# A change to a kernel

A Trainium2 kernel in raw Bass. Each change is traced through the code before it is run; then its result is given, and at the end why.

## The inputs

From the reference program:

~~~python
kernel_name = 'mk_recurrent_d2_jaxref_r8_55c615'
~~~

The reference program's inputs, by name, type and shape:

~~~text
L0_attn_x: float32 [1, 2048, 128]
L0_attn_w_dw: float32 [128, 3]
L0_attn_w_pw: float32 [128, 128]
L0_attn_w_qkv: float32 [384, 128]
L0_attn_w_o: float32 [128, 128]
L0_attn_w_gate: float32 [128, 128]
L0_attn_b_gate: float32 [128]
L0_attn_ln_g: float32 [128]
L0_attn_ln_b: float32 [128]
L0_attn_w_moe_gate: float32 [4, 128]
L0_attn_w1: float32 [4, 512, 128]
L0_attn_b1: float32 [4, 512]
L0_attn_w2: float32 [4, 128, 512]
L0_attn_b2: float32 [4, 128]
L0_ffn_Wg: float32 [128, 16]
L0_ffn_W1: float32 [16, 128, 256]
L0_ffn_b1: float32 [16, 256]
L0_ffn_W2: float32 [16, 256, 128]
L0_ffn_b2: float32 [16, 128]
L1_attn_qkv: float32 [128, 3, 16, 64]
L1_attn_q_bias: float32 [16, 64]
L1_attn_positional: float32 [32, 16, 64]
L1_attn_out_kernel: float32 [1024, 128]
L1_attn_out_bias: float32 [128]
L1_ffn_W_r: float32 [128, 128]
L1_ffn_W_k: float32 [128, 128]
L1_ffn_W_v: float32 [128, 128]
L1_ffn_mu_r: float32 [128]
L1_ffn_mu_k: float32 [128]
~~~

## The kernel

This version passes the check below. Parts that the changes do not touch are left out, as marked.

~~~python
from contextlib import ExitStack
import numpy as np
import concourse.bass as bass
from concourse import mybir
F32 = mybir.dt.float32
BF16 = mybir.dt.bfloat16
F16 = mybir.dt.float16
ACT = mybir.ActivationFunctionType
ALU = mybir.AluOpType
AX_X = mybir.AxisListType.X
AX_XY = mybir.AxisListType.XY
P = 128
T = 2048
D = 128
NT = T // P
CW = 512
NC = T // CW
# ... lines 18 to 104 left out
def layernorm(dve, step, s_ln, s_sqrt, tok, stats, mv, vare, std, rstd, newt):
# ... lines 106 to 111 left out
    dve.tensor_scalar(vare[:], mv[:, :, 1], EPS, None, ALU.add).then_inc(s_ln, 1)
    dve.wait_ge(s_sqrt, 1)
    step(dve.reciprocal(rstd[:], std[:]))
    step(dve.tensor_tensor(newt[:], rstd[:], rstd[:], ALU.mult))
    step(dve.tensor_tensor(newt[:], newt[:], vare[:], ALU.mult))
# ... lines 117 to 120 left out
def mixer0(nc, dram, keep, t0):
# ... lines 122 to 124 left out
    with ExitStack() as ctx:
# ... lines 126 to 130 left out
        vare, std, newt, nmr = (sb(n + "0", [P, NT]) for n in ("vare", "std", "newt", "nmr"))
# ... lines 132 to 161 left out
        s_ln, s_sqrt, s_norm = sem("ln_var0"), sem("ln_sqrt0"), sem("ln_ready0")
# ... lines 163 to 241 left out
        def _(pe):
# ... lines 243 to 267 left out
            def spin(k, times):
                begin(k)
                for _ in range(times):
                    pe.matmul(bank(k)[:], sel[:, 0, :], sel[:, 0:TPC, :].rearrange("p m d -> p (m d)"), start=True, stop=True)
            def finish(c, m):
                if m == 4:
                    if c == NC - 1:
                        spin(("R", c), 2)
# ... lines 276 to 281 left out
                elif m == 6:
                    if c == NC - 1:
                        spin(("O", c), 1)
# ... lines 285 to 342 left out
            def beat(u, c, m, coming, going):
                if u == SC * (NC - 1):
                    spin(("R", NC - 2), 2)
# ... lines 346 to 365 left out
            spin(("O", NC - 1), 3)
        @block.scalar
        def _(act):
# ... lines 369 to 410 left out
            def roots(k):
                r = slice(2 * TPC * k, 2 * TPC * (k + 1))
                act.wait_ge(s_ln, k + 1)
                act.activation(std[:, r], vare[:, r], ACT.Sqrt).then_inc(s_sqrt, 1)
# ... lines 415 to 431 left out
            def beat(u, c, m, coming, going):
# ... lines 433 to 448 left out
                elif HALVES_AT <= u < HALVES_AT + 2 * NC:
                    at = span((u - HALVES_AT) // 2)
                    if u % 2 == HALVES_AT % 2:
                        act.wait_ge(s_ln, 3)
                        act.activation(w1_high[:, at], w1_all[:, at], ACT.Copy, scale=scales[:, 0:1])
                    else:
                        act.activation(w1_all[:, at], w1_all[:, at], ACT.Copy, scale=scales[:, 0:1]).then_inc(s_sqrt, 1)
                elif u == UNITS + 5:
                    act.wait_ge(s_ln, 4)
                    act.activation(std[:, 0:EARLY], vare[:, 0:EARLY], ACT.Sqrt).then_inc(s_sqrt, 1)
            at_beats(beat)
        @block.gpsimd
        def _(pool):
# ... lines 462 to 490 left out
            def beat(u, c, m, coming, going):
# ... lines 492 to 498 left out
                if u == BOUND_AT + 2:
                    pool.wait_ge(s_ln, 3)
# ... lines 501 to 509 left out
        def _(dve):
# ... lines 511 to 582 left out
            def bound_scales():
                dve.wait_ge(s_rl, 1)
                step(dve.tensor_scalar(tops[:, 0:2], BOUND, 1e-30, None, ALU.max))
                dve.reciprocal(scales[:, 0:2], tops[:, 0:2]).then_inc(s_ln, 1)
# ... lines 587 to 589 left out
            def statistics_half(k):
# ... lines 591 to 599 left out
                dve.tensor_scalar(vare[:, r], mv[:, r, 1], EPS, None, ALU.add).then_inc(s_ln, 1)
                dve.wait_ge(s_sqrt, k + 1)
                step(dve.reciprocal(rstd[:, r], std[:, r]))
                step(dve.tensor_tensor(newt[:, r], rstd[:, r], rstd[:, r], ALU.mult))
                step(dve.tensor_tensor(newt[:, r], newt[:, r], vare[:, r], ALU.mult))
# ... lines 605 to 656 left out
            def early_variance():
                dve.tensor_scalar(vare[:, 0:EARLY], mv[:, 0:EARLY, 1], EPS, None, ALU.add).then_inc(s_ln, 1)
            def early_tiles():
                first = slice(0, EARLY)
                dve.wait_ge(s_sqrt, 3 + NC)
                step(dve.reciprocal(rstd[:, first], std[:, first]))
                step(dve.tensor_tensor(newt[:, first], rstd[:, first], rstd[:, first], ALU.mult))
                step(dve.tensor_tensor(newt[:, first], newt[:, first], vare[:, first], ALU.mult))
# ... lines 665 to 671 left out
            def beat(u, c, m, coming, going):
# ... lines 673 to 685 left out
                elif HALVES_AT + 2 <= u < HALVES_AT + 2 + 2 * NC and u % 2 == HALVES_AT % 2:
                    c = (u - HALVES_AT - 2) // 2
                    dve.wait_ge(s_sqrt, 3 + c)
# ... lines 689 to 708 left out
def experts0(nc, dram, keep, t0):
# ... lines 710 to 714 left out
    with ExitStack() as ctx:
# ... lines 716 to 720 left out
        vare, std, newt = (sb(n + "0b", [P, NT]) for n in ("vare", "std", "newt"))
# ... lines 722 to 747 left out
        s_ln, s_sqrt, s_hn = sem("ln_var0b"), sem("ln_sqrt0b"), sem("h_tiles")
# ... lines 749 to 1062 left out
        def _(act):
# ... lines 1064 to 1068 left out
            act.wait_ge(s_ln, 1)
            act.activation(std[:, EARLY:], vare[:, EARLY:], ACT.Sqrt).then_inc(s_sqrt, 1)
# ... lines 1071 to 1101 left out
            for n in range(len(GROUPS)):
# ... lines 1103 to 1114 left out
                elif n == ROUTED_AT + 1:
                    act.wait_ge(s_nsum, 1)
                    act.activation(ncol[:], R[0][:, 0:PAIRS], ACT.Sqrt).then_inc(s_nrt, 1)
# ... lines 1118 to 1127 left out
                elif n == ROUTED_AT + 4:
                    act.wait_ge(s_ln1, 1)
                    act.activation(std[:, 0:EARLY], vare[:, 0:EARLY], ACT.Sqrt).then_inc(s_root1, 1)
# ... lines 1131 to 1133 left out
                    act.activation(top[:], top2[:], ACT.Sqrt).then_inc(s_top, 1)
        @block.vector
        def _(dve):
# ... lines 1137 to 1188 left out
            dve.tensor_scalar(vare[:, late], mv[:, late, 1], EPS, None, ALU.add).then_inc(s_ln, 1)
            h_tiles(TPC, EARLY)
            dve.memset(counts[:], 0.0)
            dve.wait_ge(s_sqrt, 1)
            step(dve.reciprocal(rstd[:, late], std[:, late]))
            step(dve.tensor_tensor(newt[:, late], rstd[:, late], rstd[:, late], ALU.mult))
            step(dve.tensor_tensor(newt[:, late], newt[:, late], vare[:, late], ALU.mult))
# ... lines 1196 to 1303 left out
            def early_variance1():
                first = slice(0, EARLY)
                dve.tensor_scalar(vare[:, first], mv1[:, first, 1], EPS, None, ALU.add).then_inc(s_ln1, 1)
# ... lines 1307 to 1312 left out
            def early_norms1():
                first = slice(0, EARLY)
                dve.wait_ge(s_root1, 1)
                step(dve.reciprocal(rstd1[:, first], std[:, first]))
                step(dve.tensor_tensor(newt[:, first], rstd1[:, first], rstd1[:, first], ALU.mult))
                step(dve.tensor_tensor(newt[:, first], newt[:, first], vare[:, first], ALU.mult))
# ... lines 1319 to 1406 left out
def attention1(nc, dram, keep, out_dram):
# ... lines 1408 to 1413 left out
    with ExitStack() as ctx:
# ... lines 1415 to 1449 left out
        vare, std, newt = (sb(n + "1", [P, TPC]) for n in ("vare", "std", "newt"))
# ... lines 1451 to 1457 left out
        s_v, s_ln, s_sqrt, s_xn = sem("dve_step1"), sem("last_var1"), sem("last_sqrt1"), sem("xn_tiles1")
# ... lines 1459 to 1486 left out
        pro_items = [(kind, 0, c, bank.take()) for c in range(NC) for kind in ("pos", "q", "k")]
# ... lines 1488 to 1490 left out
        pro_all = pro_items + [x for a in sorted(pro_late) for x in pro_late[a] if x[3] is not None]
# ... lines 1492 to 1548 left out
        def _(sp):
# ... lines 1550 to 1579 left out
            def first_rows(c):
                staged([x[3] for x in pro_items if x[2] == c], 0)
# ... lines 1582 to 1708 left out
        def _(pe):
# ... lines 1710 to 1731 left out
                        ins = pe.matmul(out[:, at], xl[:, t], pair_w[:, 3, 0, :], start=False, stop=True)
                elif kind == "maxima":
                    pe.wait_ge(s_max, a_end(c) if ahead(p) else PRO_A + PER_A * p + {0: LEAD - NB, 1: LEAD, 2: LEAD + NB}[rel] + a_end(c))
                    ins = pe.transpose(out[0:TPC, 0:P], negm[:, rel % 2, TPC * c:TPC * (c + 1)], ident[:])
                elif kind == "turn":
                    pe.wait_ge(s_otok, 2 * NC * p + (NC + c + 2 if rel == 0 else 1))
                    for i in range(TPC):
                        ins = pe.transpose(out[:, i * P:(i + 1) * P], otok[:, TPC * c + i, :], ident[:])
                elif kind == "project":
                    _, b2, before2 = count(turn_tok, p)
                    pe.wait_ge(s_free[b2], before2 + 1)
                    w = wo[:, p + 1 + rel, :] if isinstance(p, int) else wo[:, bass.ds(p + (1 + rel), 1), :]
                    for i in range(TPC):
                        ins = pe.matmul(out[:, i * P:(i + 1) * P], oT[:, i * P:(i + 1) * P], w, start=True, stop=True)
                ins.then_inc(s_item, 1)
            def row_scores(h, a, g):
                i, cc = A_TILES[a]
                out = A[g % 2]
                diagonal = cc == i // TPC
                w = (i % TPC + 1) * P if diagonal else CW
                pe.matmul(out[:, 0:w], heads[h][QHI][0:RH, i * P:(i + 1) * P], heads[h][KHI][0:RH, cc * CW:cc * CW + w],
                          start=True, stop=True).then_inc(s_a, 1)
            def scores(h, c, j, n):
                r = max(0, j - TPC * c)
                w = CW - r * P
                out = S[n % 2]
                qh, ql, kh, kl = heads[h]
                q0, q1, k0, k1 = (c + 1) * CW - w, (c + 1) * CW, j * P, (j + 1) * P
                pe.matmul(out[:, 0:w], kh[0:KR, k0:k1], qh[0:KR, q0:q1], start=True, stop=False, skip_group_check=True)
                pe.matmul(out[:, 0:w], kl[0:RH, k0:k1], qh[0:RH, q0:q1], start=False, stop=False, skip_group_check=True)
                pe.matmul(out[:, 0:w], kh[0:RH, k0:k1], ql[0:RH, q0:q1], start=False, stop=True,
                          skip_group_check=True).then_inc(s_st, 1)
            def values(h, c, j, n):
                r = max(0, j - TPC * c)
                halved = n >= ALL - TPC * NC
                high = prob[:, n % PB, :].bitcast(BF16).rearrange("p (q e) -> p q e", e=2)
                for s in range(r, TPC):
                    cs = slice((s - r) * P, (s - r + 1) * P)
                    at = s * (HS + 1)
                    sums = A[0] if halved and s >= HALF else O[c % 2]
                    both, part = sums[:, at:at + HS + 1], sums[:, at:at + HS]
                    pe.matmul(both, high[:, cs, 1], vh[h][:, j, 0:HS + 1], start=(j == 0 and (s == 0 or halved and s == HALF)), stop=False,
                              skip_group_check=True)
                    pe.matmul(part, high[:, cs, 1], vh[h][:, j, HS + 1:VW], start=False, stop=False, skip_group_check=True)
                    ins = pe.matmul(both, plow[:, n % PB, cs], vh[h][:, j, 0:HS + 1], start=False, stop=j == TPC * c + s,
                                    skip_group_check=True)
                ins.then_inc(s_pv, 1)
            def turned_x(c):
                for i in range(TPC):
                    t = TPC * c + i
                    if t >= 2 * TPC:
                        pe.wait_ge(s_xn, t - 2 * TPC + 1)
                    ins = pe.transpose(TURNED[c][:, i * P:(i + 1) * P], early_xn[:, t, :] if c < 2 else xn[:, t, :], ident[:])
                ins.then_inc(s_turn, 1)
            def ffn(kind, c):
                n = ffn_number[(kind, c)]
                out = FFN[n % 4]
                if n == 0:
                    pe.wait_ge(s_pad, 1)
                    pe.wait_ge(s_xT, NC)
                    pe.wait_ge(s_mix, 1)
                if n >= 4:
                    pe.wait_ge(s_ffo, n - 3)
                if kind == "k_sum":
                    pe.matmul(out[:], w_mix[:, 1, 0, :], xT[:, 1 + c * CW:1 + (c + 1) * CW], start=True, stop=False)
                    ins = pe.matmul(out[:], w_mix[:, 1, 1, :], xT[:, c * CW:(c + 1) * CW], start=False, stop=True)
                elif kind == "r_sum":
                    for i in range(TPC):
                        t = c * CW + i * P
                        at = out[:, i * P:(i + 1) * P]
                        pe.matmul(at, xT[:, 1 + t:1 + t + P], w_mix[:, 0, 0, :], start=True, stop=False)
                        ins = pe.matmul(at, xT[:, t:t + P], w_mix[:, 0, 1, :], start=False, stop=True)
                else:
                    pe.wait_ge(s_kact, c + 1)
                    for i in range(TPC):
                        ins = pe.matmul(out[:, i * P:(i + 1) * P], kact[:, c % 2, i * P:(i + 1) * P], ffw[:, 2, :], start=True,
                                        stop=True)
                ins.then_inc(s_ff, 1)
            def spin(times):
                for _ in range(times):
# ... lines 1812 to 1824 stand in the diff
                if i % TPC == 0 and cc == 0:
                    pe.wait_ge(s_move[i // TPC], MOVES)
                if a >= 2:
                    pe.wait_ge(s_max, a - 1)
                row_scores(0, a, a)
                for (kind, rel, c, tok) in pro_late.get(a, ()):
                    if tok is None:
                        ffn(kind, c)
                    else:
                        item(kind, rel, c, tok, -1)
            def score_tile(p, n):
                h, (c, j) = n // NB, B_TILES[n % NB]
                if SLOTS * p + n >= 2:
                    pe.wait_ge(s_exp, SLOTS * p + n - 1)
                elif n == 0:
                    pe.wait_ge(s_ffo, len(ffn_order))
                if j == 0:
                    pe.wait_ge(s_mrow[c], 16 * (2 * p + h + 1))
                scores(h, c, j, n)
            def row_tile(p, n):
                rel, a = A_SLOTS[n]
                if p == PAIRS - 1 and rel == 2:
                    return
                i, cc = A_TILES[a]
                if i % TPC == 0 and cc == 0:
                    pe.wait_ge(s_move[i // TPC], 2 * MOVES * p + {0: MOVES, 1: 2 * MOVES, 2: 3 * MOVES}[rel])
                pe.wait_ge(s_max, PRO_A + PER_A * p + n - 1)
                row_scores(rel % 2, a, PRO_A + n)
            def slot_items(p, n):
                items = plan[p == PAIRS - 1]
                for (kind, rel, c, tok) in items[n]:
                    item(kind, rel, c, tok, p, turn_tok=turn_item(items, rel, c) if kind == "project" else None)
            def value_tile(p, m):
                h, (c, j) = m // NB, B_TILES[m % NB]
                if j == 0:
                    if 2 * NC * p + NC * h + c >= 2:
                        pe.wait_ge(s_otok, 2 * NC * p + NC * h + c)
                    if 2 * NC * p + NC * h + c == 2 * NC * PAIRS - 1:
                        pe.wait_ge(s_max, PRO_A + PER_A * (PAIRS - 1) + LEAD + NB)
                    if c == 0:
                        pe.wait_ge(s_mv[h], 16 * (p + 1))
                pe.wait_ge(s_low, SLOTS * p + m + 1)
                values(h, c, j, SLOTS * p + m)
            for n in range(0, ALL + DRAIN, 2):
                two = (n, n + 1)
                for k in two:
                    if k < ALL:
                        score_tile(*divmod(k, SLOTS))
                        row_tile(*divmod(k, SLOTS))
                        slot_items(*divmod(k, SLOTS))
                for k in two:
                    if k >= DRAIN:
                        value_tile(*divmod(k - DRAIN, SLOTS))
            for k in range(2):
                _, b, used = fin_turn[k]
                pe.wait_ge(s_free[b], used)
                pe.wait_ge(s_otok, 2 * NC * PAIRS + 1 + k)
                for i in range(HALF * k, HALF * (k + 1)):
                    ins = pe.transpose(M[b][:, i * P:(i + 1) * P], otok[:, TPC * (NC - 1) + i, :], ident[:])
                ins.then_inc(s_item, 1)
            for k in range(2):
                pe.wait_ge(s_free[fin_turn[k][1]], fin_turn[k][2] + 1)
                _, b, used = fin_project[k]
                pe.wait_ge(s_free[b], used)
                for i in range(HALF * k, HALF * (k + 1)):
                    ins = pe.matmul(M[b][:, i * P:(i + 1) * P], oT[:, i * P:(i + 1) * P], wo[:, PAIRS, :], start=True, stop=True)
                ins.then_inc(s_item, 1)
        @block.scalar
        def _(act):
            def item(kind, rel, c, tok, p, highs):
                it = max(p, 0) if isinstance(p, int) else p
                done, b, _ = count(tok, it)
                a0, a1 = c * CW, (c + 1) * CW
                if kind in ("pos", "project"):
                    return
                act.wait_ge(s_item, done)
                if kind in ("q", "k"):
                    if not ahead(p) and kind == "q":
                        act.wait_ge(s_move[c], 2 * MOVES * (p + 1))
                    if kind == "q":
                        act.activation(stage[QHI][:, a0:a1], M[b][:], ACT.Identity, bias=bq[:, p + 1:p + 2]).then_inc(s_high, 1)
                    else:
                        act.activation(stage[KHI][:, a0:a1], M[b][:], ACT.Copy).then_inc(s_high, 1)
                elif kind == "v":
                    if not ahead(p) and c == 0:
                        for h in (0, 1):
                            act.wait_ge(s_mv[h], 16 * (p + 1))
                    act.activation(stage_v[:, TPC * c:TPC * (c + 1), :, 0:HS],
                                   M[b][:].rearrange("p (n h d) -> p n h d", n=TPC, h=2), ACT.Copy).then_inc(s_high, 1)
                elif kind == "maxima":
                    if rel > 0:
                        act.wait_ge(s_mrow[c], 16 * (2 * p + rel))
                    act.activation(mrow[:, c, :], M[b][0:TPC, 0:P], ACT.Copy, scale=1.0 / M_UNIT).then_inc(s_free[b], 1)
                elif kind == "turn":
                    act.activation(oT[:], M[b][:], ACT.Copy).then_inc(s_free[b], 1)
            def high_x(c):
                act.wait_ge(s_turn, c + 1)
                act.activation(xh[:, c * CW:(c + 1) * CW], TURNED[c][:], ACT.Copy).then_inc(s_xh, 1)
            def full_x(c):
                act.wait_ge(s_xl, c + 1)
                act.activation(xT[:, 1 + c * CW:1 + (c + 1) * CW], TURNED[c][:], ACT.Copy).then_inc(s_xT, 1)
            def ffn(kind, c):
                n = ffn_number[(kind, c)]
                out = FFN[n % 4]
                act.wait_ge(s_ff, n + 1)
                if kind == "k_sum":
                    if c >= 1:
                        act.wait_ge(s_kact, c)
                    act.activation(krelu[:], out[:], ACT.Relu).then_inc(s_ffo, 1)
                    act.wait_ge(s_ffo, n + 1)
                    if c >= 2:
                        act.wait_ge(s_ff, ffn_number[("kv_sum", c - 2)] + 1)
                    act.activation(kact[:, c % 2, :], krelu[:], ACT.Square).then_inc(s_kact, 1)
                elif kind == "r_sum":
                    if c >= 2:
                        act.wait_ge(s_gate, c - 1)
                    act.activation(rsig[:, c % 2, :], out[:], ACT.Sigmoid).then_inc(s_ffo, 1)
                else:
                    if c >= 2:
                        act.wait_ge(s_gate, c - 1)
                    act.activation(kvs[:, c % 2, :], out[:], ACT.Copy).then_inc(s_ffo, 1)
            def late(a):
                for (kind, rel, c, tok) in pro_late.get(a, ()):
                    if tok is None:
                        ffn(kind, c)
                    else:
                        item(kind, rel, c, tok, -1, 0)
            high_x(0)
            for c in range(NC):
                if c + 1 < NC:
                    high_x(c + 1)
                for (kind, rel, c2, tok) in pro_items[3 * c:3 * c + 3]:
                    item(kind, rel, c2, tok, -1, 0)
                full_x(c)
                if c == 0:
                    act.wait_ge(s_ln, 1)
                    act.activation(std[:], vare[:], ACT.Sqrt).then_inc(s_sqrt, 1)
            for a in range(PRO_A):
                late(a)
            def exps(p, n):
                h, (c, j) = n // NB, B_TILES[n % NB]
                k, w = SLOTS * p + n, CW - max(0, j - TPC * c) * P
                act.wait_ge(s_st, k + 1)
                if k >= PB:
                    act.wait_ge(s_pv, k - PB + 1)
                act.activation(prob[:, k % PB, 0:w], S[k % 2][:, 0:w], ACT.Exp,
                               scale=sigma[:, 2 * p + h:2 * p + h + 1]).then_inc(s_exp, 1)
            def scaled(p, m):
                h, (c, j) = m // NB, B_TILES[m % NB]
                if j < TPC * (c + 1) - 1:
                    return
                g = 2 * NC * p + NC * h + c
                if h == 0 and c == 0:
                    act.wait_ge(s_item, count(turn_item(plan[p == PAIRS - 1], -1, 3), p)[0])
                if g == 0:
                    act.wait_ge(s_otok, 1)
                if g == 2 * NC * PAIRS - 1:
                    for k in range(2):
                        act.wait_ge(s_rec, g + 1 + k)
                        scaled_tiles(h, c, (O[c % 2], A[0])[k], HALF * k, HALF * (k + 1))
                        _, b, _ = fin_turn[k]
                        act.wait_ge(s_item, fin_turn[k][0] + 1)
                        at = slice(HALF * k * P, HALF * (k + 1) * P)
                        act.activation(oT[:, at], M[b][:, at], ACT.Copy).then_inc(s_free[b], 1)
                    return
                act.wait_ge(s_rec, g + 1)
                scaled_tiles(h, c, O[c % 2], 0, TPC)
            def scaled_tiles(h, c, sums, s0, s1):
                for s in range(s0, s1):
                    ins = act.activation(otok[:, TPC * c + s, HS * h:HS * (h + 1)],
                                         sums[:, s * (HS + 1):s * (HS + 1) + HS], ACT.Copy,
                                         scale=rsum[:, c % 2, s:s + 1])
                ins.then_inc(s_otok, 1)
            def negated(k):
                if k == 0:
                    act.wait_ge(s_gate, NC)
                at = slice(k % 2 * (CW // 2), (k % 2 + 1) * (CW // 2))
                g = gate[:, TPC * (k // 2):TPC * (k // 2 + 1), :].rearrange("p n d -> p (n d)")
                act.activation(negated_exp[:, k // 2, at], g[:, at], ACT.Exp, scale=-1.0).then_inc(s_silu, 1)
            for n in range(ALL + SCALE):
                if n < ALL:
                    exps(*divmod(n, SLOTS))
                    p, at = divmod(n, SLOTS)
                    for (kind, rel, c, tok) in plan[p == PAIRS - 1][at]:
                        item(kind, rel, c, tok, p, 0)
                    if n in NEGATED:
                        negated(NEGATED[n])
                if n >= SCALE:
                    scaled(*divmod(n - SCALE, SLOTS))
        @block.vector
        def _(dve):
            def item(kind, rel, c, tok, p, high):
                it = max(p, 0) if isinstance(p, int) else p
                done, b, _ = count(tok, it)
                a0, a1 = c * CW, (c + 1) * CW
                if kind in ("maxima", "turn"):
                    return
                dve.wait_ge(s_item, done)
                if kind == "pos":
                    if not ahead(p):
                        dve.wait_ge(s_plow, NC * p + c + 1)
                    ins = dve.scalar_tensor_tensor(turned[:, c, :], M[b][:], bpos[:, p + 1:p + 2], angle[:, a0:a1], ALU.add, ALU.mult)
                elif kind == "project":
                    if p == 0 and rel < 0:
                        dve.wait_ge(s_bias, 16)
                    s = acc[:, TPC * c:TPC * (c + 1), :]
                    ins = dve.tensor_tensor(s, M[b][:].rearrange("p (n d) -> p n d", d=D), s, ALU.add)
                else:
                    dve.wait_ge(s_high, HIGHS * (p + 1) + high + 1)
                    if kind == "q":
                        ins = dve.scalar_tensor_tensor(stage[QLO][:, a0:a1], M[b][:], bq[:, p + 1:p + 2], stage[QHI][:, a0:a1],
                                                       ALU.add, ALU.subtract)
                    elif kind == "k":
                        ins = dve.tensor_tensor(stage[KLO][:, a0:a1], M[b][:], stage[KHI][:, a0:a1], ALU.subtract)
                    elif kind == "v":
                        t = slice(TPC * c, TPC * (c + 1))
                        ins = dve.tensor_tensor(stage_v[:, t, :, HS + 1:VW], M[b][:].rearrange("p (n h d) -> p n h d", n=TPC, h=2),
                                                stage_v[:, t, :, 0:HS], ALU.subtract)
                ins.then_inc(s_free[b], 1)
            def join_pos(c, step, p):
                k = NC * (p + 1) + c
                a0, a1 = c * CW, (c + 1) * CW
                if step == 0:
                    dve.wait_ge(s_shift[c], 16 * (p + 2))
                    dve.tensor_tensor(shifted[:, c, :], turned[0:2 * FREQS, c, :], shifted[:, c, :], ALU.add).then_inc(s_psum, 1)
                elif step == 1:
                    dve.wait_ge(s_move[c], 2 * MOVES * (p + 1))
                    dve.wait_ge(s_psum, k + 1)
                    dve.tensor_copy(stage_pos[:, 0, a0:a1], shifted[:, c, :]).then_inc(s_phigh, 1)
                else:
                    dve.wait_ge(s_phigh, k + 1)
                    dve.tensor_tensor(stage_pos[:, 1, a0:a1], shifted[:, c, :], stage_pos[:, 0, a0:a1], ALU.subtract).then_inc(s_plow, 1)
            def row_max(h, a, g, p, head):
                i, cc = A_TILES[a]
                w = (i % TPC + 1) * P if cc == i // TPC else CW
                dve.wait_ge(s_a, g + 1 + PER_A * p)
                last = cc == i // TPC
                out = negm[:, h, i:i + 1] if last else part[:, i % 2, cc:cc + 1]
                before = 3e38
                if g + PER_A * p >= 2:
                    dve.wait_ge(s_max, g - 1 + PER_A * p)
                if cc > 0:
                    dve.wait_ge(s_max, g + PER_A * p)
                    before = part[:, i % 2, cc - 1:cc]
                if cc == 0 and not last:
                    dve.tensor_reduce(out, A[g % 2][:, 0:w], AX_X, ALU.max, negate=True).then_inc(s_max, 1)
                else:
                    add = mask_rows[:, CW + P - w:CW + P] if last else mask_rows[:, 0:w]
                    dve.tensor_tensor_reduce(junk[:, g % 2, 0:w], A[g % 2][:, 0:w], add, -1.0, before, ALU.add, ALU.min,
                                             out).then_inc(s_max, 1)
            steps = [0]
            def step(ins):
                steps[0] += 1
                ins.then_inc(s_v, 1)
                dve.wait_ge(s_v, steps[0])
            def normal(c):
                for i in range(TPC * c, TPC * (c + 1)):
                    dve.tensor_scalar(xn[:, i, :], x_tok[:, i, :], mv[:, i, 0:1], rstd[:, i:i + 1], ALU.subtract,
                                      ALU.mult).then_inc(s_xn, 1)
            def low_x(c):
                dve.wait_ge(s_xh, c + 1)
                dve.tensor_tensor(xl[:, c * CW:(c + 1) * CW], TURNED[c][:], xh[:, c * CW:(c + 1) * CW],
                                  ALU.subtract).then_inc(s_xl, 1)
            def last_statistics():
                for i in range(EARLY, NT):
                    ins = dve.bn_stats(stats[:, i, :], x_tok[:, i, :])
                step(ins)
                for i in range(EARLY, NT):
                    ins = dve.bn_aggr(mv[:, i, :], stats[:, i, :])
                step(ins)
                dve.tensor_scalar(vare[:], mv[:, EARLY:NT, 1], EPS, None, ALU.add).then_inc(s_ln, 1)
            def last_norms():
                r = rstd[:, EARLY:NT]
                dve.wait_ge(s_sqrt, 1)
                step(dve.reciprocal(r, std[:]))
                step(dve.tensor_tensor(newt[:], r, r, ALU.mult))
                step(dve.tensor_tensor(newt[:], newt[:], vare[:], ALU.mult))
                step(dve.tensor_scalar(newt[:], newt[:], -0.5, 1.5, ALU.mult, ALU.add))
                step(dve.tensor_tensor(r, r, newt[:], ALU.mult))
            highs = [0]
            def first_item(kind, rel, c, tok):
                item(kind, rel, c, tok, -1, highs[0])
# ... lines 2107 to 2127 stand in the diff
                for (kind, rel, c, tok) in pro_late.get(a, ()):
                    if tok is not None:
                        first_item(kind, rel, c, tok)
            high = highs[0]
            def inverted(p, m):
                h, (c, j) = m // NB, B_TILES[m % NB]
                if j == TPC * (c + 1) - 1:
                    dve.wait_ge(s_pv, SLOTS * p + m + 1)
                    sums = O[c % 2][:, 0:TPC * (HS + 1)].rearrange("p (s v) -> p s v", v=HS + 1)[:, :, HS]
                    if SLOTS * p + m == ALL - 1:
                        sums = A[0][:, 0:TPC * (HS + 1)].rearrange("p (s v) -> p s v", v=HS + 1)[:, :, HS]
                        dve.reciprocal(rsum[:, c % 2, HALF:TPC], sums[:, HALF:TPC]).then_inc(s_rec, 1)
                        return
                    dve.reciprocal(rsum[:, c % 2, :], sums).then_inc(s_rec, 1)
                elif SLOTS * p + m == ALL - 3:
                    dve.wait_ge(s_pv, ALL - 2)
                    sums = O[c % 2][:, 0:TPC * (HS + 1)].rearrange("p (s v) -> p s v", v=HS + 1)[:, :, HS]
                    dve.reciprocal(rsum[:, c % 2, 0:HALF], sums[:, 0:HALF]).then_inc(s_rec, 1)
            def flat(x, c):
                return x[:, TPC * c:TPC * (c + 1), :].rearrange("p n d -> p (n d)")
            def opened(c, op, k):
                w = CW // (8 if op == "inverse" else 2)
                at = slice(k * w, (k + 1) * w)
                e, g = negated_exp[:, c, at], flat(gate, c)[:, at]
                dve.wait_ge(s_silu, 2 * c + 2)
                dve.wait_ge(s_v, steps[0])
                if op == "plus":
                    ins = dve.scalar_tensor_tensor(e, e, 1.0, e, ALU.add, ALU.max)
                elif op == "inverse":
                    ins = dve.reciprocal(e, e)
                else:
                    ins = dve.tensor_tensor(g, g, e, ALU.mult)
                ins.then_inc(s_v, 1)
                steps[0] += 1
            fins = [0]
            def finished(ins):
                ins.then_inc(s_fin, 1)
                fins[0] += 1
            def finish(c):
                if fins[0] == 0:
                    dve.wait_ge(s_v, steps[0])
                kind, rel = ("project", -1) if c == NC - 1 else ("project", 0)
                tok = next(x[3] for n in range(SLOTS) for x in plan[True][n] if x[:3] == (kind, rel, c))
                dve.wait_ge(s_free[tok[1]], count(tok, PAIRS - 1)[2] + 1)
                s = flat(acc, c)
                finished(dve.tensor_tensor(s, s, flat(gate, c), ALU.mult))
                dve.wait_ge(s_fin, fins[0])
                finished(dve.tensor_tensor(s, s, flat(x_tok, c), ALU.add))
            def last_half(k):
                at = slice(HALF * k * P, HALF * (k + 1) * P)
                n, b, _ = fin_project[k]
                s, g = flat(acc, NC - 1)[:, at], flat(gate, NC - 1)[:, at]
                dve.wait_ge(s_item, n + 1)
                if k == 0:
                    dve.wait_ge(s_fin, fins[0])
                finished(dve.tensor_tensor(g, M[b][:, at], g, ALU.mult))
                dve.wait_ge(s_fin, fins[0])
                finished(dve.tensor_tensor(s, s, g, ALU.add))
            for n in range(ALL + DRAIN + 2):
                if n < ALL:
                    p, at = divmod(n, SLOTS)
                    last = p == PAIRS - 1
                    rel, a = A_SLOTS[at]
                    if not (last and rel == 2):
                        row_max(rel % 2, a, PRO_A + at, p, 2 * p + rel)
                    high = high if at else 0
                    for (kind, rel, c, tok) in plan[last][at]:
                        item(kind, rel, c, tok, p, high)
                        high += kind in ("q", "k", "v")
                    if at >= JOIN_SLOT and (at - JOIN_SLOT) % 2 == 0 and (at - JOIN_SLOT) // 2 < len(JOINS) and not last:
                        join_pos(*JOINS[(at - JOIN_SLOT) // 2], p)
                    if n in OPENED:
                        opened(*OPENED[n])
                    if last and at in FINISHED:
                        finish(FINISHED[at])
                if n >= DRAIN + 2:
                    inverted(*divmod(n - DRAIN - 2, SLOTS))
            for k in range(2):
                last_half(k)
KEEP_BOTH = [("ident", [P, P], F32), ("ones", [P, P], F32)]
# ... lines 2208 to 2303 left out
~~~

## The check

Each version is built for the chip and then run in the instruction-level simulator with its race detector on. The run must end, and the outputs must be finite and agree with the reference within bounds. A version can fail by a data race, a semaphore race, a deadlock, NaN or inf, wrong values, a read of memory that it has not written, or a refusal by the build. The simulator fills memory that was never written with NaN and refuses most reads of bytes that still belong to an earlier tile. The race detector takes semaphore waits and drains, with what follows from them, as order. Queue order serves between TensorE's matmuls and transposes, except in the row-tile case below; on another engine it does not order a compute instruction's write after an earlier compute instruction's read, whatever the distance. It also counts as data races, when nothing orders them, two engines on one PSUM bank and 32-partition quadrant, reads included; two matmuls from different row tiles of one tiling mode into one bank and quadrant; and two Pool instructions in which different Q7 cores both read or both write the same 16 partitions, the cores being counted from each operand's start partition. A wait on an engine's compute instruction covers its earlier compute instructions. Most reads of SBUF or PSUM bytes last written under another tensor's name are refused, padding included.

## Change 1, to the kernel above

~~~diff
--- before.py
+++ after.py
@@ -1812,13 +1812,14 @@
                     pe.matmul(A[1][:], pair_w[:, 0, 0, :], pair_w[:, 0:2, :, :].rearrange("p k h q -> p (k h q)"), start=True,
                               stop=True)
             turned_x(0)
+            turned_x(1)
             for c in range(NC):
-                if c + 1 < NC:
-                    turned_x(c + 1)
                 if c > 0:
-                    spin(6)
+                    spin(3)
                 for (kind, rel, c2, tok) in pro_items[3 * c:3 * c + 3]:
                     item(kind, rel, c2, tok, -1)
+                if c + 2 < NC:
+                    turned_x(c + 2)
             pe.wait_ge(s_table, 64)
             for a in range(PRO_A):
                 i, cc = A_TILES[a]
@@ -2107,21 +2108,22 @@
                 highs[0] += kind in ("q", "k", "v")
             dve.memset(xT[:, 0:1], 0.0).then_inc(s_pad, 1)
             low_x(0)
+            low_x(1)
             first_item(*pro_items[0])
             normal(2)
-            last_statistics()
             for x in pro_items[1:3]:
                 first_item(*x)
-            low_x(1)
-            first_item(*pro_items[3])
+            low_x(2)
+            last_statistics()
+            for x in pro_items[3:6]:
+                first_item(*x)
             last_norms()
             normal(3)
-            for x in pro_items[4:6]:
+            for x in pro_items[6:9]:
                 first_item(*x)
-            for c in range(2, NC):
-                low_x(c)
-                for x in pro_items[3 * c:3 * c + 3]:
-                    first_item(*x)
+            low_x(3)
+            for x in pro_items[9:12]:
+                first_item(*x)
             dve.wait_ge(s_mask, 16)
             for a in range(PRO_A):
                 row_max(0, a, a, 0, 0)
~~~

### Trace

1. The diff, in order.
 - PE: `turned_x(1)` is hoisted ahead of the loop, `turned_x(c + 2)` comes after the items of chunk c, and `spin(6)` becomes `spin(3)`. This touches TURNED banks, A[1], `s_turn` and waits on `s_xn`.
 - DVE: `low_x(1)` moves before `pro_items[0]`. It touches `xl`, `TURNED[1]`, `s_xh` and `s_xl`.
 - DVE: `last_statistics()` moves from after `normal(2)` to after the q and k items of chunk 0 and a new early `low_x(2)`. It touches `stats`, `mv`, `vare`, `s_v` and `s_ln`.
 - DVE: the items of chunk 1 become one group before `last_norms()` and `normal(3)`. The items of chunk 2 follow, then `low_x(3)`, then the items of chunk 3.
 - The ACT program is not in the diff.

2. PE order, run by hand with NC = 2048/512 = 4.
 - Old: x0; c=0: x1, items 0; c=1: x2, spin 6, items 1; c=2: x3, spin 6, items 2; c=3: spin 6, items 3.
 - New: x0, x1; c=0: items 0, x2; c=1: spin 3, items 1, x3; c=2: spin 3, items 2; c=3: spin 3, items 3.
 - Apart from the spin length, the two sequences are identical.
 - Does a shorter spin remove an order? The printed spin matmuls have `start=True, stop=True` into `A[1]`, and the printed lines of the body carry no increment or wait. The Trainium skill says MATMULs start and complete in program order, so PE's own writes remain ordered. The spins feed no count, so this hunk closes.

3. The wait in `turned_x`: for t >= 8, `pe.wait_ge(s_xn, t - 2 * TPC + 1)`, with TPC = CW/P = 4.
 - Chunk 2 needs `s_xn` = 1 to 4, which come from `normal(2)`. That is still placed after `first_item(*pro_items[0])`, whose input is items 0 on PE, and items 0 precede x2. No circle appears there.
 - Chunk 3 needs `s_xn` = 5 to 8 from `normal(3)`, which is after the chunk 1 items on DVE. On PE, items 1 precede x3. That pair has a consistent order, provided that DVE reaches it.

4. DVE `low_x(1)`: `dve.wait_ge(s_xh, c + 1)` asks for `s_xh` >= 2.
 - ACT runs `high_x(0)`, then at c=0 `high_x(1)`, before any item. These need `s_turn` >= 1 and 2, and PE supplies both before items 0.
 - So `s_xh` reaches 2 without any action of DVE's, and the early `low_x(1)` returns. It reads `TURNED[1]` after ACT's read of the same bank has completed through `s_xh`, so the two engines are ordered on it.

5. DVE items 0: pos waits `s_item`. q and k wait `s_high` >= HIGHS*0 + 0 + 1 = 1 and then 2, because p = -1 and `highs` runs 0, 1.
 - ACT's c=0 items raise `s_high` for q0 and k0 straight after `high_x(1)`. The printed `s_free` increments keep the same item order as before.
 - This part completes, and DVE arrives at the new `low_x(2)`.

6. Does `low_x(2)` get `s_xh` >= 3? The only increment of `s_xh` printed is in `high_x`: `act.activation(xh[...], TURNED[c][:], ACT.Copy).then_inc(s_xh, 1)`. The third one is `high_x(2)`. ACT's loop is:
 - c=0: `high_x(1)`, q0, k0, `full_x(0)`, then `if c == 0: act.wait_ge(s_ln, 1)` and the Sqrt of `vare`.
 - c=1: `high_x(2)`, q1, k1, `full_x(1)`.
 So `high_x(2)` sits behind the wait for `s_ln` >= 1 in ACT's own program, and the wait is at the head of a strict FIFO (the Trainium skill's queue statement for ScalarE). ACT does get that far: `full_x(0)` waits `s_xl` >= 1, which `low_x(0)` gives.

7. Who raises `s_ln` in this block? `s_ln` here is `sem("last_var1")`, and the printed increment is the last line of `last_statistics()`: `dve.tensor_scalar(vare[:], mv[:, EARLY:NT, 1], EPS, None, ALU.add).then_inc(s_ln, 1)`. In the new DVE order this call stands after `low_x(2)`:
 - DVE: `low_x(2)` waits `s_xh` >= 3 while it stands at 2; `last_statistics()` is behind it.
 - ACT: waits `s_ln` >= 1 while it stands at 0; `high_x(2)` is behind it.
 Each engine holds the other's increment behind its own wait.

8. Could the old order have the same circle? Old DVE ran `last_statistics()` directly after `normal(2)`, before `low_x(1)`, and `low_x(2)` only in the closing loop. `s_ln` was raised with `s_xh` at 2 or less, so ACT passed its Sqrt and went on to `high_x(2)`. The circle is made by this change alone.

9. Can another line break the circle? PE does not touch `s_ln` or `s_xh` in the printed parts. The tiles of x2 may be ready (`s_turn` = 3), yet that does not move ACT past its earlier wait. SP's and Pool's lines are partly left out, but they have no reason in the printed code to raise a variance count.

10. Remaining places, briefly.
 - `last_norms()` and `normal(3)` follow `last_statistics()`, so `rstd` would be ordered by `step` if reached.
 - Items 2 and 3 keep their sequence, hence `highs` keeps its numbers.
 - Up to the stop, the early `low_x(1)` writes columns 512 to 1023 of `xl`, a region disjoint from chunk 0's, with no added reader.
 None of these produces a race before the stop.

11. Weighing: the mutual wait of DVE on `s_xh` >= 3 and ACT on `s_ln` >= 1 is certain on every schedule, and it is met during the first chunk, before any output exists. The forecast is that the run stops without ending.

Verdict before the run: it deadlocks (chance of passing: 2 in 100).

### Result

The version deadlocked.

~~~text
DeadlockException: Deadlock detected!
simulate(): machine quiescent with 60 timeline(s) still parked — deadlock:
  core 0 I-19115: parked on SemWait { wait: SyncWait { sync_type: semaphore, id: 206, ant_name: Some("last_var1"), wait_mode: sem_ge_imm, wait_value: Some(1), wait_reg: None }, receive_overhead_ns: 8 }
  core 0 I-21910: parked on SemWait { wait: SyncWait { sync_type: semaphore, id: 239, ant_name: Some("x_high"), wait_mode: sem_ge_imm, wait_value: Some(3), wait_reg: None }, receive_overhead_ns: 7 }
[cut]
~~~

## Trying a fix

Step 7 found it: `last_var1` waiting for 1 is ACT's wait on `s_ln`, and `x_high` waiting for 3 is DVE's in `low_x(2)`. A repair can raise `s_ln` before DVE waits for `high_x(2)`; swapping the two calls suffices, and `low_x(2)` stays early.

~~~diff
--- before.py
+++ after.py
@@ -2114,6 +2114,6 @@
             for x in pro_items[1:3]:
                 first_item(*x)
+            last_statistics()
             low_x(2)
-            last_statistics()
             for x in pro_items[3:6]:
                 first_item(*x)
~~~

With `s_ln` raised first, ACT passes its Sqrt and reaches `high_x(2)`; PE's chunk 2 transposes need only `normal(2)`, already issued. Later, `normal(3)` precedes the chunk 2 items, so `high_x(3)` and `low_x(3)` can follow. Item order and the `s_high` numbers stay. The remaining risk is a left-out wait in PE's `item` or an alias among the `TURNED` banks; the unchanged PE order makes either unlikely. Chance of passing: 90 in 100.

The patched version passed the check.

The run confirms that the deadlock is gone; the patched version was not run on a chip. The patch cures the fault and gives up only `low_x(2)` ahead of the statistics. ACT's `s_ln` wait is the other place to mend. No hunk was tested alone. The creation of `s_xh` is left out; the cure by swapping two calls bears out its match to "x_high", as the only wait in `low_x(2)` is for `s_xh` at 3. "need only `normal(2)`": on PE those transposes also stand behind the chunk 0 items.

## Why change 1 failed

An engine that stands at a wait issues nothing behind it. Here the rule comes from the program order of ACT and of DVE. Before the change, `last_statistics()` ran before any DVE wait for the third count, so ACT could always pass its Sqrt. A chip run, not run here, would hang too: the Trainium skill's hang page names unsatisfiable semaphore waits as a usual cause.

The trace in hindsight. The forecast was right. Steps 6 and 7 decided it, and step 8's contrast with the old order also holds. Step 9 rested on left-out SP and Pool lines, with "they have no reason in the printed code"; the parked wait on "last_var1" settles that nothing else raised it. Step 2's reading of the spins holds: the whole body of `spin` is printed, its one matmul standing at the head of the diff's first hunk, and the patched version keeps those three-trip spins.

To carry over. When a wait comes to stand ahead of an increment on one engine, whichever of the two was moved, find every wait on other engines that needs that increment, and check that the count which the first wait awaits can be reached without passing any of them.
